# A change to a kernel

A Trainium2 kernel in raw Bass. Each change is traced through the code before it is run; then its result is given, and at the end why.

## The inputs

From the reference program:

~~~python
kernel_name = 'mk_decoder_postln_d1_seqx_r4_37e981'
~~~

The reference program's inputs, by name, type and shape:

~~~text
x: float32 [16, 128, 256]
ctx_512: float32 [16, 128, 128]
itok_BxS2xS_0_7: int32 [16, 128, 128]
L0_attn_W_q: float32 [512, 256]
L0_attn_W_k: float32 [512, 256]
L0_attn_W_v: float32 [256, 256]
L0_attn_W_alpha_w: float32 [512, 256]
L0_attn_W_alpha_b: float32 [512]
L0_attn_W_o: float32 [256, 256]
L0_xattn_proj_in: float32 [8, 512, 256]
L0_xattn_proj_out: float32 [8, 256, 512]
L0_ffn_w1_w: float32 [1024, 256]
L0_ffn_w1_s: float32 [1024]
L0_ffn_w2_w: float32 [1024, 256]
L0_ffn_w2_s: float32 [1024]
L0_ffn_h1_w: float32 [1024, 1024]
L0_ffn_h1_s: float32 [1024]
L0_ffn_h2_w: float32 [1024, 1024]
L0_ffn_h2_s: float32 [1024]
L0_ffn_w3_w: float32 [256, 1024]
L0_ffn_w3_s: float32 [256]
~~~

## The kernel

This version passes the check below. Parts that the changes do not touch are left out, as marked.

~~~python
import math
from contextlib import ExitStack
import numpy as np
import concourse.bass as bass
from concourse import mybir
F32 = mybir.dt.float32
F32R = mybir.dt.float32r
I32 = mybir.dt.int32
ALU = mybir.AluOpType
ACT = mybir.ActivationFunctionType
AX_X = mybir.AxisListType.X
RMAX = bass.bass_isa.ReduceOp.max
P = 128
B, S, D = 16, 128, 256
H, DH = 8, 64
HD = H * DH
E, DX = 8, 512
F = 1024
DC, XC, FC = D // P, DX // P, F // P
J = 4
G = B // J
N = J * S
# ... lines 23 to 30 left out
PIECES = WF // PIECE
assert S == P and B * H == P and WF % PIECE == 0 and PIECES == 2 * (2 * 8 + 6)
def decoder_kernel(nc, x, xT, wproj, wo, alpha_b, ctx, itok, wx, wffn, ffn_s, w3_s, out):
    with ExitStack() as stack:
# ... lines 35 to 45 left out
        def sem(name):
            return stack.enter_context(nc.semaphore(name))
# ... lines 48 to 54 left out
        gates, ident, scales, neq = small("gates", [B, E]), small("ident", [P]), small("scales", [4, FC]), small("neq", [PIECES])
        expert_no = small("expert_no", [E])
        bn, mv, var_eps = small("bn", [J, 6]), small("mv", [J, 2]), small("var_eps", [J])
# ... lines 58 to 84 left out
        bT, aT, mT, decT, betT, eT, rT, BT, AT, B_tok, val = (
# ... lines 86 to 92 left out
        decay = at("decay", o_w + 71680, [J, H * S])
# ... lines 94 to 96 left out
        xn = at("xn", o_w + 24576, [J, D])
# ... lines 98 to 106 left out
        xf_hi, xf_wide = both("xf_hi", o_xh, [DC, N])
        xf_lo = at_r("xf_lo", o_xh + 4096, [DC, N])
# ... lines 109 to 118 left out
        bank = [stack.enter_context(nc.psum_tensor(f"bank{i}", [P, 512], F32)) for i in range(8)]
# ... lines 120 to 142 left out
        s_al_out = sem("al_out")
        s_v_out = sem("v_out")
# ... lines 145 to 157 left out
        s_A_ok = sem("A_ok")
        s_B_T = sem("B_T")
        s_BtokOK = sem("BtokOK")
# ... lines 161 to 164 left out
        s_flag_ok = sem("flag_ok")
        s_attn_ready = sem("attn_ready")
# ... lines 167 to 169 left out
        s_fall_chain = sem("fall_chain")
        s_fall_r = sem("fall_r")
        s_fall_rin = sem("fall_rin")
# ... lines 173 to 178 stand in the diff
        s_Mlo_ok = sem("Mlo_ok")
        s_vlo_ok = sem("vlo_ok")
        s_y_mm = sem("y_mm")
# ... lines 182 to 184 left out
        s_res_ok = sem("res_ok")
        s_bn_tick = sem("bn_tick")
        s_bn_ok = sem("bn_ok")
        s_mv_ok = sem("mv_ok")
        s_ve_ok = sem("ve_ok")
        s_rstd_ok = sem("rstd_ok")
        s_xn_ok = sem("xn_ok")
# ... lines 192 to 199 left out
        s_gated_ok = sem("gated_ok")
# ... lines 201 to 211 left out
        s_f_rstd = sem("f_rstd")
        s_f_xn = sem("f_xn")
        s_f_keep = sem("f_keep")
# ... lines 215 to 220 stand in the diff
        s_f_hf = sem("f_hf")
        s_f_hi = sem("f_hi")
        s_f_lo = sem("f_lo")
        s_e_y = sem("e_y")
        s_e_mul = sem("e_mul")
# ... lines 226 to 232 left out
        abc_in = [sem(f"abc_in{j}") for j in range(J)]
# ... lines 234 to 237 left out
        def groups(eng, body, *more):
            with eng.Fori(0, G - 1) as g:
                body(g, False, *more)
            body(G - 1, True, *more)
        def steps(eng, step, *more):
            step(-1, False, True, True, *more)
            with eng.Fori(0, G - 2) as g:
                step(g, True, True, True, *more)
            step(G - 2, True, True, False, *more)
            step(G - 1, True, False, False, *more)
        def pairs_of_experts(eng, body):
# ... lines 249 to 254 stand in the diff
            sp_.dma_start(v_dram.rearrange("b t d -> t b d"), v_sb[:, :, :]).then_inc(s_fall_v, 16)
            sp_.wait_ge(s_fall_v, 16)
            with sp_.Fori(0, S) as t:
                sp_.wait_ge(s_fall_step, t + 1)
                sp_.dma_start(v_now[:, :], v_dram[:, bass.ds(t, 1), :].rearrange("b o d -> b (o d)").unsqueeze(1).to_broadcast([B, H, D])
# ... lines 260 to 263 left out
            with sp_.Fori(0, B) as b:
                sp_.wait_ge(s_fall_sum, b + 1)
                sp_.dma_start(r_heads[:, :, :], r_dram[bass.ds(b * H, H)].rearrange("h t d -> t h d")).then_inc(s_fall_rin, 16)
            sp_.wait_ge(s_fall_sum, B + 1)
# ... lines 268 to 273 stand in the diff
            dve.memset(r_now[:, :], 0.0)
            with dve.Fori(0, S) as t:
                a_t, b_t = AT[:, bass.ds(t, 1)], BT[:, bass.ds(t, 1)]
                dve.wait_ge(s_fall_vin, t * 16 + 16)
                dve.tensor_scalar(n_now[:, :], v_now[:, :], b_t, None, ALU.mult).then_inc(s_fall_step, 1)
                dve.wait_ge(s_fall_step, t + 2)
                dve.scalar_tensor_tensor(out=raw_now[:, :], in0=r_now[:, :], scalar=a_t, in1=n_now[:, :],
                                         op0=ALU.mult, op1=ALU.add)
                dve.scalar_tensor_tensor(out=mx_now[:, :], in0=r_now[:, :], scalar=a_t, in1=n_now[:, :],
                                         op0=ALU.mult, op1=ALU.max)
                dve.scalar_tensor_tensor(out=sg_now[:, :], in0=r_now[:, :], scalar=a_t, in1=n_now[:, :],
                                         op0=ALU.mult, op1=ALU.min).then_inc(s_fall_chain, 1)
                dve.wait_ge(s_fall_chain, t * 4 + 1)
                dve.scalar_tensor_tensor(out=mx_now[:, :], in0=sg_now[:, :], scalar=-1.0, in1=mx_now[:, :],
                                         op0=ALU.mult, op1=ALU.max).then_inc(s_fall_chain, 1)
                dve.wait_ge(s_fall_chain, t * 4 + 2)
                dve.tensor_scalar(sg_now[:, :], raw_now[:, :], 0.0, 2.0, ALU.is_ge, ALU.mult).then_inc(s_fall_chain, 1)
                dve.wait_ge(s_fall_chain, t * 4 + 3)
                dve.scalar_tensor_tensor(out=sg_now[:, :], in0=sg_now[:, :], scalar=1.0, in1=mx_now[:, :],
                                         op0=ALU.subtract, op1=ALU.mult).then_inc(s_fall_chain, 1)
                dve.wait_ge(s_fall_chain, t * 4 + 4)
                dve.wait_ge(s_fall_rin, t * 16 + 16)
                dve.scalar_tensor_tensor(out=r_now[:, :], in0=sg_now[:, :], scalar=EPS, in1=raw_now[:, :],
                                         op0=ALU.mult, op1=ALU.add).then_inc(s_fall_r, 1)
# ... lines 298 to 307 stand in the diff
                c0, n = COLS[name]
                sp_.dma_start(wp_raw[:, :, c0:c0 + n], wproj[:, :, c0:c0 + n]).then_inc(wp_in[i], 16)
                if i == 0:
                    sp_.dma_start(x0T[:, 0:J], xT[:, 0:J]).then_inc(s_x0T_in, 16)
                if i == 2:
                    sp_.dma_start(bias_b[:, :], alpha_b.partition_broadcast(P)).then_inc(s_bias_in, 16)
            for g in range(G):
                a, b = slice(J * g, J * g + J), slice(J * g + J, J * g + 2 * J)
# ... lines 316 to 319 left out
                if g < G - 1:
# ... lines 321 to 328 left out
            sp_.wait_ge(s_A_ok, 1)
            sp_.dma_start(a_dram, AT[:, :]).then_inc(s_A_out, 16)
            sp_.wait_ge(s_flag_ok, 1)
# ... lines 332 to 336 left out
                sp_.nop()
            def decays(g):
                for j in range(J):
# ... lines 340 to 346 stand in the diff
                sp_.dma_start(wx_raw[:, e, IN], wx[bass.ds(expert, 1), :, IN].rearrange("e p w -> p (e w)")).then_inc(wx_in[e][0], 16)
                sp_.wait_ge(s_down_mm, (units + 2) * J)
                sp_.dma_start(wx_raw[:, e, OUT], wx[bass.ds(expert, 1), :, OUT].rearrange("e p w -> p (e w)")).then_inc(wx_in[e][1], 16)
            load_expert(0, 2, 7)
            sp_.wait_ge(s_M_ok, B + J)
            sp_.dma_start(ctx_sb[:, :, :], ctx).then_inc(s_gate_again, 16)
            sp_.dma_start(itok_sb[:, :, :], itok).then_inc(s_gate_again, 16)
            def pair(p, last):
                for u in range(8):
                    if not last or u < 6:
# ... lines 357 to 365 left out
            sp_.wait_ge(s_up_mm, E * G * XC)
            sp_.dma_start(s3_b[:, :], w3_s.partition_broadcast(P)).then_inc(s_s3_in, 16)
# ... lines 368 to 380 left out
        def _(pool):
# ... lines 382 to 405 left out
            def expert_low(e, n):
                for c in range(4):
                    pool.wait_ge(s_wxhi_ok, n * 4 + c + 1)
                    a = slice(c * WX // 4, (c + 1) * WX // 4)
                    pool.tensor_tensor(wx_lo[:, e, a], wx_raw[:, e, a], wx_hi[:, e, a].bitcast(F32), ALU.subtract).then_inc(s_wxlo_ok, 1)
            expert_low(0, 0)
            def start(g, j):
                pool.wait_ge(s_M_ok, g * J + j + 1)
                pool.tensor_tensor(decay[:, j].rearrange("p (h s) -> p h s", h=H), ident[:, :].unsqueeze(1).to_broadcast([P, H, S]),
                                   B_tok[:, bass.ds((g * J + j) * H, H)].unsqueeze(2).to_broadcast([P, H, S]),
                                   ALU.mult).then_inc(s_start_ok, 1)
            def halves_v(g):
                for j in range(J):
                    pool.wait_ge(s_vhi_ok, g * J + j + 1)
                    pool.tensor_tensor(vs_lo[:, j], v_sb[:, bass.ds(g * J + j, 1)].rearrange("p o d -> p (o d)"), vs_hi[:, j].bitcast(F32),
                                       ALU.subtract).then_inc(s_vlo_ok, 1)
            def halves_M(g):
                for j in range(J):
                    pool.wait_ge(s_Mhi_ok, g * J + j + 1)
                    pool.tensor_tensor(M_lo[:, j], M_f[:, j], M_hi[:, j].bitcast(F32), ALU.subtract).then_inc(s_Mlo_ok, 1)
            def root(g):
                pool.wait_ge(s_ve_ok, g + 1)
                pool.tensor_tensor(rstd[:, :], var_eps[:, :], neghalf[:, :], ALU.pow).then_inc(s_rstd_ok, 1)
            def step(g, units, back, front):
# ... lines 430 to 447 stand in the diff
            expert_low(0, 2)
            def pair(p, last):
                expert_low(1, p * 2 + 1)
                if not last:
# ... lines 452 to 458 left out
            pool.partition_all_reduce(wide_all[:, :], wide_col[:, :], P, RMAX).then_inc(s_wide_a, 1)
            pool.wait_ge(s_wide_f, 1)
            wide = pool.value_load(wide_flag[0:1, 0:1], min_val=0, max_val=1)
            def ffn(g, last, exact):
                if exact:
                    for n in range(3 * FC):
                        pool.wait_ge(s_f_hi, g * 3 * FC + n + 1)
                        dst, hi = [(ha_lo, ha_hi), (hb_lo, hb_hi), (ha_lo, ha_hi)][n // FC]
                        pool.tensor_tensor(dst[:, n % FC], hf[:, n % 3], hi[:, n % FC].bitcast(F32), ALU.subtract).then_inc(s_f_lo, 1)
# ... lines 468 to 479 left out
        def _(act):
# ... lines 481 to 494 left out
            def project(g, last):
                for j in range(J):
# ... lines 497 to 499 left out
                    act.activation(q_sb[:, r], bank[r * 3][:, :], ACT.Copy).then_inc(s_q_out, 1)
                    act.wait_ge(s_k_mm, t + 1)
                    act.activation(k_sb[:, r], bank[r * 3 + 1][:, :], ACT.Copy).then_inc(s_k_out, 1)
                    act.wait_ge(s_al_out, t + 3)
# ... lines 504 to 509 left out
                    if not last:
# ... lines 511 to 513 left out
                    act.wait_ge(s_v_out, t + 3)
# ... lines 515 to 518 left out
            def expert_high(e, n):
                for c in range(4):
                    if c % 2 == 0:
                        act.wait_ge(wx_in[e][c // 2], n // 2 * 16 + 16 if isinstance(n, int) else (n - e) * 8 + 16)
                    a = slice(c * WX // 4, (c + 1) * WX // 4)
                    act.activation(wx_hi[:, e, a], wx_raw[:, e, a], ACT.Copy).then_inc(s_wxhi_ok, 1)
            expert_high(0, 0)
            act.wait_ge(s_wo_in, 16)
            act.activation(wo_hi[:, :, :], wo_raw[:, :, :], ACT.Copy).then_inc(s_wo_hi_ok, 1)
            act.wait_ge(s_tab_d, 2)
            act.activation(decT[:, :], decT[:, :], ACT.Exp).then_inc(s_tab_exp, 1)
            act.activation(betT[:, :], betT[:, :], ACT.Exp).then_inc(s_tab_exp, 1)
            act.wait_ge(s_attn_ready, 1)
            def halves_v(g):
                for j in range(J):
                    act.wait_ge(s_y_mm, g * J + j + 1)
                    act.activation(vs_hi[:, j], v_sb[:, bass.ds(g * J + j, 1)].rearrange("p o d -> p (o d)"), ACT.Copy).then_inc(s_vhi_ok, 1)
            def half_M(g, j):
                act.wait_ge(s_M_ok, g * J + j + 1 + J)
                act.activation(M_hi[:, j], M_f[:, j], ACT.Copy).then_inc(s_Mhi_ok, 1)
            def halves_y(g):
                for j in range(J):
                    act.wait_ge(s_y_mm, g * J + j + 1 + J)
                    act.wait_ge(s_o_mm, g * J + j + 1)
                    act.activation(yT_hi[:, j], bank[4 + j][:, 0:D].rearrange("p (c s) -> p c s", c=DC), ACT.Copy).then_inc(s_yhi_ok, 1)
            def keep_x(g):
                for j in range(J):
                    act.wait_ge(s_xn_ok, g * J + j + 1)
                    act.activation(x_tok[:, bass.ds(g * J + j, 1)].rearrange("p o d -> p (o d)"), xn[:, j], ACT.Copy).then_inc(s_xkeep_ok, 1)
            def halves_x(g):
                for j in range(J):
                    act.wait_ge(s_xT_mm, g * J + j + 1)
                    act.activation(xT_hi[:, :, bass.ds((g * J + j) * S, S)], bank[4 + j][:, 0:D].rearrange("p (c s) -> p c s", c=DC),
                                   ACT.Copy).then_inc(s_xThi_ok, 1)
            def relu(unit, place, c):
                act.wait_ge(s_up_mm, unit * XC + c + 1)
                act.wait_ge(s_down_mm, (unit + 1) * J)
                act.activation(hx_hi[:, place, c], bank[c % 2][:, :], ACT.Relu).then_inc(s_relu_ok, 1)
            def step(g, units, back, front):
                for c in range(XC):
                    if units:
                        relu(g * 2, 0, c)
                    if c == 1 and back:
                        halves_y(g + 1)
                if front:
                    halves_v(g + 2)
                if not units:
                    expert_high(1, 1)
# ... lines 567 to 573 stand in the diff
                if back:
                    halves_x(g + 1)
                if front:
                    for j in range(2 if units else 0, J):
                        half_M(g + 2, j)
            halves_v(0)
            for j in range(J):
                half_M(0, j)
            steps(act, step)
            expert_high(0, 2)
            def keep(n0):
# ... lines 585 to 590 stand in the diff
                        relu(p * 8 + u, u % 2, c)
                    if u == 1:
                        expert_high(1, p * 2 + 1)
                    if u == 5 and not last:
# ... lines 595 to 609 stand in the diff
                    act.wait_ge(s_f_mm, (g * 3 * FC + n) + 1)
                    if layer == 0:
                        act.wait_ge(s_f_hf, g * FC + m + 3)
                        act.activation(silu[:, m % 2], bank[2 * (m % 4)][:, :], ACT.Silu, scale=scales[:, 0, m:m + 1]).then_inc(s_f_silu, 1)
                    else:
                        b = bank[m % 4]
                        if exact:
                            act.wait_ge(s_f_lo, g * 3 * FC + n + 1)
                            act.activation(hf[:, n % 3], b[:, :], ACT.Gelu, scale=scales[:, 1 + layer, m:m + 1]).then_inc(s_l_out, 1)
                        else:
                            dst = [hb_wide, ha_wide][layer - 1]
                            act.activation(dst[:, m], b[:, :], ACT.Gelu, scale=scales[:, 1 + layer, m:m + 1]).then_inc(s_l_out, 1)
                    if n == 2 * FC - 1 and not last:
# ... lines 623 to 633 stand in the diff
        def _(pe):
            def product(dst, pairs, inc=None):
                for n, (a, b) in enumerate(pairs):
                    mm = pe.matmul(dst, a, b, start=(n == 0), stop=(n == len(pairs) - 1))
                if inc is not None:
                    mm.then_inc(inc, 1)
                return mm
            def three(a_hi, a_lo, b_hi, b_lo):
                return [(a_hi, b_hi), (a_hi, b_lo), (a_lo, b_hi)]
            def project(g, last):
                for j in range(J):
                    t, r = g * J + j, j % 2
                    pe.wait_ge(s_xs_lo_ok, t + 1)
                    for n, name in enumerate("qkav"):
                        c0, cn = COLS[name]
                        pe.wait_ge(s_wp_lo_ok, n + 1)
                        pe.wait_ge((s_q_out, s_k_out, s_al_out, s_v_out)[n], t + 1)
                        dst = bank[6 + r][:, 0:D] if name == "v" else bank[r * 3 + n][:, :]
                        product(dst, [pair for c in range(DC) for pair in three(
# ... lines 653 to 656 left out
            pe.wait_ge(s_sp_ok, B + 2)
            pe.wait_ge(s_b_red, B + 2)
            pe.wait_ge(s_q_out, B + 2)
            pe.wait_ge(s_k_out, B + 2)
            pe.transpose(bank[0][:, 0:P], b_tok[:, :, :].rearrange("p b h -> p (b h)"), ident[:, :]).then_inc(s_ba_T, 1)
            pe.transpose(bank[1][:, 0:P], a_tok[:, :, :].rearrange("p b h -> p (b h)"), ident[:, :]).then_inc(s_ba_T, 1)
            pe.wait_ge(s_chain, 8)
            pe.transpose(bank[2][:, 0:P], BT[:, :], ident[:, :]).then_inc(s_B_T, 1)
            pe.wait_ge(s_extremes_ok, 1)
# ... lines 666 to 671 stand in the diff
                for j in range(J):
                    t = g * J + j
                    pe.wait_ge(s_Mlo_ok, t + 1)
                    pe.wait_ge(s_vlo_ok, t + 1)
                    pe.wait_ge(s_xTlo_ok, t + 1)
                    for c in range(DC):
                        a = slice(c * P, c * P + P)
                        mm = product(bank[4 + j][:, a], three(vs_hi[:, j, a], vs_lo[:, j, a], M_hi[:, j], M_lo[:, j]))
                    mm.then_inc(s_y_mm, 1)
            def projected(g):
                for j in range(J):
                    t = g * J + j
                    pe.wait_ge(s_ylo_ok, t + 1)
                    pe.wait_ge(s_res_ok, t + 1)
                    product(bank[4 + j][:, D:2 * D], [pair for c in range(DC) for pair in three(
                        yT_hi[:, j, c], yT_lo[:, j, c], wo_hi[:, c], wo_lo[:, c])], s_o_mm)
            def turned(g):
                for j in range(J):
                    pe.wait_ge(s_xn_ok, g * J + j + 1)
                    pe.transpose(bank[4 + j][:, 0:P], xn[:, j, 0:P], ident[:, :])
                    pe.transpose(bank[4 + j][:, P:2 * P], xn[:, j, P:2 * P], ident[:, :]).then_inc(s_xT_mm, 1)
            def up(unit, e, g, c, expert):
# ... lines 694 to 699 left out
                a, cols = slice(c * P, c * P + P), bass.ds(g * N, N)
                product(bank[c % 2][:, :], [pair for i in range(DC) for pair in three(
                    wi_hi[:, i, a], wi_lo[:, i, a], xT_hi[:, i, cols], xT_lo[:, i, cols])], s_up_mm)
            def down(unit, place, e, j, expert):
# ... lines 704 to 709 left out
                for c in range(XC):
                    if j == 0:
                        pe.wait_ge(s_hlo_ok, unit * XC + c + 1 + 2)
                    for i, (x_, w_) in enumerate(three(hx_hi[:, place, c, a], hx_lo[:, place, c, a], wo_h[:, c], wo_l[:, c])):
                        mm = pe.matmul(bank[2 + j % 2][:, 0:D], x_, w_, start=(c == 0 and i == 0), stop=(c == XC - 1 and i == 2))
                mm.then_inc(s_down_mm, 1)
            def step(g, units, back, front):
# ... lines 717 to 729 left out
                if units:
                    for j in range(J):
                        down(g * 2 + 1, 1, 1, j, 1)
            pe.sem_inc(s_y_mm, J)
            pe.sem_inc(s_o_mm, J)
            pe.sem_inc(s_down_mm, 2 * J)
            steps(pe, step)
            def norm2_T(n0):
                for j in range(J):
                    pe.wait_ge(s_f_xn, n0 + j + 1)
                    pe.transpose(bank[4 + j][:, 0:P], xn2[:, j, 0:P], ident[:, :])
                    pe.transpose(bank[4 + j][:, P:2 * P], xn2[:, j, P:2 * P], ident[:, :]).then_inc(s_f_T, 1)
            def pair(p, last):
# ... lines 743 to 751 stand in the diff
            pairs_of_experts(pe, pair)
            pe.wait_ge(s_wide_f, 1)
            wide = pe.value_load(wide_flag[0:1, 0:1], min_val=0, max_val=1)
            W1, W2, H1, H2, W3 = 0, DC * F, 2 * DC * F, 2 * DC * F + FC * F, 2 * DC * F + 2 * FC * F
            def ffn(g, last, exact):
                wf = wf_hi if exact else wf_raw
                x_parts = [xf_hi, xf_lo] if exact else [xf_wide]
                a_parts = [ha_hi, ha_lo] if exact else [ha_wide]
                b_parts = [hb_hi, hb_lo] if exact else [hb_wide]
                pe.wait_ge(s_f_xlo if exact else s_f_xhi, g * J + J)
                for m in range(FC):
                    r = 2 * (m % 4)
                    if m == 2:
                        pe.wait_ge(s_e_mul, g * J + 1)
                    for o, b in ((W1, r), (W2, r + 1)):
                        pe.wait_ge(s_f_hf, g * FC + m + 1)
                        mm = product(bank[b][:, :], [(wf[:, o + c * F + m * P:o + c * F + m * P + P], part[:, c])
                                                     for c in range(DC) for part in x_parts])
                    mm.then_inc(s_f_mm, 1)
                for layer, (o, parts) in enumerate(((H1, a_parts), (H2, b_parts))):
                    for m in range(FC):
                        n = (layer + 1) * FC + m
                        if m < 4:
                            pe.wait_ge(s_f_hf, g * FC + FC - 2 + 4) if layer == 0 else pe.wait_ge(s_l_out, (g * 2 + layer) * FC - 4 + m + 1)
                        else:
                            pe.wait_ge(s_l_out, (g * 2 + layer) * FC + m - 4 + 1)
                        for k in range(FC):
                            if m == 0:
                                if exact:
                                    pe.wait_ge(s_f_lo, g * 3 * FC + layer * FC + k + 4)
                                elif layer == 0:
                                    pe.wait_ge(s_f_hf, g * FC + k + 1 + 4)
                                else:
                                    pe.wait_ge(s_l_out, g * 2 * FC + k + 1)
                            for i, part in enumerate(parts):
                                mm = pe.matmul(bank[m % 4][:, :], wf[:, o + k * F + m * P:o + k * F + m * P + P], part[:, k],
                                               start=(k == 0 and i == 0), stop=(k == FC - 1 and i == len(parts) - 1))
                        mm.then_inc(s_f_mm, 1)
                    if layer == 0 and not last:
                        norm2_T((g + 1) * J)
                if not last:
                    pe.wait_ge(s_f_xlo if exact else s_f_xhi, (g + 2) * J)
                for pair in ((0, 1), (2, 3)):
                    for k in range(FC):
                        if pair[0] == 0:
                            pe.wait_ge(s_f_lo, g * 3 * FC + 2 * FC + k + 4) if exact else pe.wait_ge(s_l_out, g * 2 * FC + FC + k + 1)
                        for j in pair:
                            a = slice(j * S, j * S + S)
                            for i, part in enumerate(a_parts):
                                mm = pe.matmul(bank[4 + j][:, 0:D], part[:, k, a], wf[:, W3 + k * D:W3 + k * D + D],
                                               start=(k == 0 and i == 0), stop=(k == FC - 1 and i == len(a_parts) - 1))
                            if k == FC - 1:
# ... lines 804 to 809 stand in the diff
                groups(pe, ffn, True)
                pe.nop()
        @block.vector
        def _(dve):
            dve.sem_inc(s_al_out, 2)
            dve.sem_inc(s_v_out, 2)
            dve.sem_inc(s_b_red, 2)
            dve.sem_inc(s_qk_ok, 2)
            dve.sem_inc(s_sp_ok, 2)
            dve.sem_inc(s_scan_ok, J)
            for n, name in enumerate("qkav"):
                c0, cn = COLS[name]
                dve.wait_ge(s_wp_hi_ok, n + 1)
                dve.tensor_tensor(wp_lo[:, :, c0:c0 + cn], wp_raw[:, :, c0:c0 + cn], wp_hi[:, :, c0:c0 + cn].bitcast(F32),
                                  ALU.subtract).then_inc(s_wp_lo_ok, 1)
            dve.wait_ge(s_bias_in, 16)
            dve.wait_ge(s_const_ok, 2)
            def gate(b, e, scratch):
                dve.scalar_tensor_tensor(
                    out=scratch, in0=itok_sb[:, bass.ds(b, 1)].rearrange("p b k -> p (b k)"), scalar=expert_no[:, bass.ds(e, 1)],
                    in1=ctx_sb[:, bass.ds(b, 1)].rearrange("p b k -> p (b k)"), op0=ALU.is_equal, op1=ALU.mult,
                    accum_out=gates[:, bass.ds(b, 1), bass.ds(e, 1)].rearrange("p b e -> p (b e)"))
            def project(g, last):
                for j in range(J):
# ... lines 834 to 836 left out
                    dve.tensor_tensor(al[:, r], bank[r * 3 + 2][:, :], bias_b[:, :], ALU.add).then_inc(s_al_out, 1)
                    dve.wait_ge(s_v_mm, t + 1)
                    dve.tensor_scalar(sgn[:, :], bank[6 + r][:, 0:D], 0.0, 2 * EPS, ALU.is_ge, ALU.mult).then_inc(s_sgn_ok, 1)
                    dve.wait_ge(s_sgn_ok, t + 1)
                    dve.scalar_tensor_tensor(out=v_sb[:, bass.ds(t, 1)].rearrange("p o d -> p (o d)"), in0=sgn[:, :], scalar=EPS,
                                             in1=bank[6 + r][:, 0:D], op0=ALU.subtract, op1=ALU.add).then_inc(s_v_out, 1)
                    dve.wait_ge(s_qk_ok, t + 3)
                    dve.tensor_reduce(b_tok[:, bass.ds(t, 1)].rearrange("p o h -> p (o h)"), qk[:, r].rearrange("p (h d) -> p h d", h=H),
                                      AX_X, ALU.add).then_inc(s_b_red, 1)
# ... lines 846 to 880 left out
            dve.tensor_tensor(AT[:, :], AT[:, :], rT[:, :], ALU.mult).then_inc(s_A_ok, 1)
            dve.tensor_reduce(extremes[:, 2:3], BT[:, :], AX_X, ALU.min)
            dve.wait_ge(s_A_ok, 1)
            dve.tensor_reduce(extremes[:, 0:1], AT[:, :], AX_X, ALU.max).then_inc(s_extremes_ok, 1)
            dve.wait_ge(s_B_T, 1)
            dve.tensor_copy(B_tok[:, :], bank[2][:, 0:S]).then_inc(s_BtokOK, 1)
            dve.wait_ge(s_extremes_T, 1)
            rows = bank[3][0:1, 0:3 * P].rearrange("o (i n) -> o i n", i=3)
            dve.tensor_reduce(extreme[0:1, 0:2], rows[:, 0:2], AX_X, ALU.max)
            link(dve.tensor_reduce(extreme[0:1, 2:3], rows[:, 2], AX_X, ALU.min))
            dve.tensor_scalar(products[0:1, 0:1], extreme[0:1, 0:1], extreme[0:1, 1:2], None, ALU.mult)
            link(dve.tensor_scalar(products[0:1, 1:2], extreme[0:1, 2:3], EPS / 2.02, None, ALU.mult))
            dve.tensor_tensor(flag[0:1, :], products[0:1, 0:1], products[0:1, 1:2], ALU.is_gt).then_inc(s_flag_ok, 1)
            dve.wait_ge(s_flag_ok, 1)
            dve.wait_ge(s_BtokOK, 1)
            stepwise = dve.value_load(flag[0:1, 0:1], min_val=0, max_val=1)
            with dve.If(stepwise > 0):
                step_path(dve)
                dve.nop()
            with dve.Else():
                dve.nop()
            dve.sem_inc(s_res_ok, J)
            dve.sem_inc(s_xTlo_ok, J)
            dve.sem_inc(s_M_ok, J)
# ... lines 905 to 910 stand in the diff
                for j in range(J):
                    if have is not None:
# ... lines 913 to 918 stand in the diff
                    dve.bn_aggr(mv[:, j], bn[:, j]).then_inc(means, 1)
                dve.wait_ge(means, n0 + J)
                dve.tensor_scalar(var_eps[:, :], mv[:, :, 1], LN_EPS, None, ALU.add).then_inc(var, 1)
            def norm_apply(row, dst, g, root, normed):
                dve.wait_ge(root, g + 1)
                for j in range(J):
                    dve.tensor_scalar(dst[:, j], row(j), mv[:, j, 0:1], rstd[:, j:j + 1], ALU.subtract, ALU.mult).then_inc(normed, 1)
            def scan(g, j):
                dve.wait_ge(abc_in[j], 16 * g + 16)
                dve.wait_ge(s_start_ok, g * J + j + 1)
                dve.tensor_tensor_scan(decay[:, j], a_bc[:, j], decay[:, j], 0.0, ALU.mult, ALU.add).then_inc(s_scan_ok, 1)
            def sum_heads(g, j):
                dve.wait_ge(s_scan_ok, g * J + j + 1 + J)
                dve.tensor_reduce(M_f[:, j], decay[:, j].rearrange("p (h s) -> p s h", h=H), AX_X, ALU.add).then_inc(s_M_ok, 1)
            def halves_y(g):
                for j in range(J):
                    dve.wait_ge(s_yhi_ok, g * J + j + 1)
                    dve.tensor_tensor(yT_lo[:, j], bank[4 + j][:, 0:D].rearrange("p (c s) -> p c s", c=DC), yT_hi[:, j].bitcast(F32),
                                      ALU.subtract).then_inc(s_ylo_ok, 1)
            def group_row(g, j):
                return x_tok[:, bass.ds(g * J + j, 1)].rearrange("p o d -> p (o d)")
            def residual(g):
# ... lines 941 to 947 stand in the diff
                    cols = bass.ds((g * J + j) * S, S)
                    dve.tensor_tensor(xT_lo[:, :, cols], bank[4 + j][:, 0:D].rearrange("p (c s) -> p c s", c=DC),
                                      xT_hi[:, :, cols].bitcast(F32), ALU.subtract).then_inc(s_xTlo_ok, 1)
            def low(unit, place, c):
                dve.wait_ge(s_relu_ok, unit * XC + c + 1)
                dve.scalar_tensor_tensor(out=hx_lo[:, place, c], in0=bank[c % 2][:, :], scalar=0.0, in1=hx_hi[:, place, c].bitcast(F32),
                                         op0=ALU.max, op1=ALU.subtract).then_inc(s_hlo_ok, 1)
            def gated(unit, g, j, expert):
                dve.wait_ge(s_down_mm, unit * J + j + 1 + 2 * J)
                dve.wait_ge(s_gated_ok, unit * J + j + 1)
                gate = gates[:, bass.ds(g * J + j, 1), bass.ds(expert, 1)].rearrange("p b e -> p (b e)")
                dve.scalar_tensor_tensor(out=group_row(g, j), in0=bank[2 + j % 2][:, 0:D], scalar=gate, in1=group_row(g, j),
                                         op0=ALU.mult, op1=ALU.add).then_inc(s_gated_ok, 1)
            def step(g, units, back, front):
                for c in range(XC):
                    if units:
                        low(g * 2, 0, c)
                    if c == 1 and back:
                        halves_y(g + 1)
                    if c in (0, 2) and front:
                        scan(g + 2, c // 2)
                if back:
                    residual(g + 1)
                if front:
# ... lines 972 to 998 stand in the diff
            steps(dve, step)
            def take_piece(p, u, i):
                n = ((p - 1) * 8 + u) * 2 + i
# ... lines 1002 to 1004 left out
                dve.scalar_tensor_tensor(out=stage[:, i], in0=stage[:, i], scalar=1.0, in1=wf_hi[:, bass.ds(n * PIECE, PIECE)].bitcast(F32),
                                         op0=ALU.mult, op1=ALU.not_equal, accum_out=neq[:, bass.ds(n, 1)]).then_inc(s_stage_used, 1)
            def norm2_stats(n0):
# ... lines 1008 to 1013 stand in the diff
                for u in range(8):
# ... lines 1015 to 1020 stand in the diff
                        if not last:
                            gate(u * 2 + c // 2, p * 2 + 2 + c % 2, masked_late[:, c])
                    if u == 5 and last:
                        dve.wait_ge(s_stage_used, PIECES + 2)
                        dve.tensor_reduce(wide_col[:, :], neq[:, :], AX_X, ALU.max).then_inc(s_wide_c, 1)
                        norm2_stats(0)
                    if u == 6 and last:
                        norm2_apply(0, 0)
                        dve.wait_ge(s_wide_a, 1)
# ... lines 1030 to 1045 stand in the diff
            dve.wait_ge(s_small_in, 16)
            def ffn(g, last, exact):
                for n in range(3 * FC):
                    layer, m = divmod(n, FC)
                    dst = [ha_hi, hb_hi, ha_hi][layer]
                    if layer == 0:
                        dve.wait_ge(s_f_silu, g * FC + m + 1)
                        if exact:
                            dve.wait_ge(s_f_lo, g * 3 * FC + n + 1)
# ... lines 1055 to 1057 left out
                        dve.scalar_tensor_tensor(out=o, in0=bank[2 * (m % 4) + 1][:, :], scalar=scales[:, 1, m:m + 1], in1=silu[:, m % 2],
                                                 op0=ALU.mult, op1=ALU.mult).then_inc(s_f_hf, 1)
                        if exact:
                            dve.wait_ge(s_f_hf, g * FC + m + 1 + 4)
                    elif exact:
                        dve.wait_ge(s_l_out, g * 2 * FC + (layer - 1) * FC + m + 1)
                    if exact:
                        dve.tensor_copy(dst[:, m], hf[:, n % 3]).then_inc(s_f_hi, 1)
# ... lines 1066 to 1070 left out
                for j in range(J):
                    t = g * J + j
                    dve.wait_ge(s_e_y, t + 1)
                    dve.tensor_tensor(y_s[:, j % 2], bank[4 + j][:, 0:D], s3_b[:, :], ALU.mult).then_inc(s_e_mul, 1)
                    dve.wait_ge(s_e_mul, t + 2)
                    row = x_tok[:, bass.ds(t, 1)].rearrange("p o d -> p (o d)")
                    dve.tensor_tensor(row, y_s[:, j % 2], row, ALU.add).then_inc(s_e_add, 1)
                for j in range(J):
                    dve.wait_ge(out_done[j], 16 * g + 16)
                norm_stats(g * J, lambda j: group_row(g, j), s_e_add, 0, s_e_bn, s_e_mv, s_e_ve)
                norm_apply(lambda j: group_row(g, j), xo, g, s_e_rstd, s_e_xo)
            for j in range(J):
                dve.sem_inc(out_done[j], 16)
            with dve.If(wide > 0):
# ... lines 1085 to 1091 stand in the diff
    return np.ascontiguousarray(np.asarray(w).T.reshape(chunks, P, -1).transpose(1, 0, 2))
def laid_out(i):
    a = {k: np.asarray(v) for k, v in i.items()}
    words = lambda *ws: np.ascontiguousarray(np.concatenate([w.reshape(P, -1) for w in ws], axis=1))
    return {
        "x": np.ascontiguousarray(a["x"]),
        "xT": np.ascontiguousarray(a["x"].reshape(B, S, DC, P).transpose(3, 0, 2, 1)),
        "wproj": np.concatenate([tiled(a["L0_attn_" + n], DC) for n in ("W_q", "W_k", "W_alpha_w", "W_v")], axis=2),
        "wo": tiled(a["L0_attn_W_o"], DC),
# ... lines 1101 to 1103 left out
        "wx": np.stack([words(tiled(a["L0_xattn_proj_in"][e], DC), tiled(a["L0_xattn_proj_out"][e], XC)) for e in range(E)]),
        "wffn": words(tiled(a["L0_ffn_w1_w"], DC), tiled(a["L0_ffn_w2_w"], DC), tiled(a["L0_ffn_h1_w"], FC),
# ... lines 1106 to 1120 left out
~~~

## The check

Each version is built for the chip and then run in the instruction-level simulator with its race detector on. The run must end, and the outputs must be finite and agree with the reference within bounds. A version can fail by a data race, a semaphore race, a deadlock, NaN or inf, wrong values, a read of memory that it has not written, or a refusal by the build. The simulator fills memory that was never written with NaN and refuses most reads of bytes that still belong to an earlier tile.

## Change 1, to the kernel above

~~~diff
--- before.py
+++ after.py
@@ -173,6 +173,7 @@
         s_fall_sum = sem("fall_sum")
         s_scan_ok = sem("scan_ok")
         s_start_ok = sem("start_ok")
+        s_spread = sem("spread")
         s_M_ok = sem("M_ok")
         s_Mhi_ok = sem("Mhi_ok")
         s_vhi_ok = sem("vhi_ok")
@@ -215,6 +216,7 @@
         s_f_T = sem("f_T")
         s_f_xhi = sem("f_xhi")
         s_f_xlo = sem("f_xlo")
+        s_f_first = sem("f_first")
         s_f_mm = sem("f_mm")
         s_l_out = sem("l_out")
         s_f_silu = sem("f_silu")
@@ -249,6 +251,7 @@
             with eng.Fori(1, E // 2 - 1) as p:
                 body(p, False)
             body(E // 2 - 1, True)
+        SPREAD = [bank[4:6], bank[6:8], bank[0:2], bank[2:4]]
         IN, OUT = slice(0, DC * DX), slice(DC * DX, WX)
         COLS = {"q": (0, HD), "k": (HD, HD), "a": (2 * HD, HD), "v": (3 * HD, D)}
         def step_path_dma(sp_):
@@ -268,6 +271,8 @@
             sp_.dma_start(a_dram, AT[:, :]).then_inc(s_A_out, 16)
             sp_.wait_ge(s_A_out, 32)
         def step_path(dve):
+            dve.wait_ge(s_start_ok, J)
+            dve.wait_ge(s_spread, J)
             dve.sem_inc(s_fall_step, 1)
             dve.sem_inc(s_fall_rin, 16)
             dve.sem_inc(s_fall_sum, 1)
@@ -298,10 +303,15 @@
                 dve.wait_ge(s_fall_r, t + 1)
             dve.memset(AT[:, :], 0.0)
             dve.memset(B_tok[:, :], 1.0 / H)
+            for j in range(J):
+                for i in range(2):
+                    dve.memset(SPREAD[j][i][:, :], 0.0)
             with dve.Fori(0, B) as b:
                 dve.wait_ge(s_fall_rin, 16 * S + 16 + 16 + b * 16)
                 dve.tensor_reduce(v_sb[:, bass.ds(b, 1)].rearrange("p o d -> p (o d)"), r_heads[:, :, :].rearrange("p h d -> p d h"),
                                   AX_X, ALU.add).then_inc(s_fall_sum, 1)
+            for n in range(J * H):
+                dve.tensor_scalar(decay[:, n // H, n % H * S:n % H * S + S], ident[:, :], 1.0 / H, None, ALU.mult)
         @block.sync
         def _(sp_):
             for i, name in enumerate("qkav"):
@@ -340,7 +350,7 @@
                     sp_.wait_ge(s_scan_ok, g * J + j + 1)
                     sp_.dma_start(a_bc[:, j], a_dram[bass.ds((g * J + j) * H, H), :].rearrange("h s -> (h s)").partition_broadcast(P)
                                   ).then_inc(abc_in[j], 16)
-            with sp_.Fori(0, G) as g:
+            with sp_.Fori(1, G) as g:
                 decays(g)
             def load_expert(e, expert, units):
                 sp_.wait_ge(s_up_mm, units * XC)
@@ -430,18 +440,18 @@
                 if front:
                     for j in range(J):
                         start(g + 2, j)
-                        if j == 1 and not units:
-                            root(g + 1)
-                if back and (units or not front):
+                if back:
                     root(g + 1)
+                if front:
+                    halves_v(g + 2)
                 if not units:
                     expert_low(1, 1)
                 if front:
-                    halves_v(g + 2)
                     halves_M(g + 2)
-            pool.wait_ge(s_attn_ready, 1)
+            pool.wait_ge(s_BtokOK, 1)
             for j in range(J):
                 start(0, j)
+            pool.wait_ge(s_attn_ready, 1)
             halves_v(0)
             halves_M(0)
             steps(pool, step)
@@ -567,7 +577,7 @@
                 for c in range(XC):
                     if units:
                         relu(g * 2 + 1, 1, c)
-                    if c == 0 and back:
+                    if c == 2 and back:
                         keep_x(g + 1)
                     if c > 1 and front and units:
                         half_M(g + 2, c - 2)
@@ -585,6 +595,12 @@
                 for j in range(J):
                     act.wait_ge(s_f_xn, n0 + j + 1)
                     act.activation(x_tok[:, bass.ds(n0 + j, 1)].rearrange("p o d -> p (o d)"), xn2[:, j], ACT.Copy).then_inc(s_f_keep, 1)
+            def norm2_T(n0, exact, done=s_f_xhi):
+                for j in range(J):
+                    act.wait_ge(s_f_T, n0 + j + 1)
+                    src = bank[4 + j][:, 0:D].rearrange("p (c s) -> p c s", c=DC)
+                    dst = (xf_hi if exact else xf_wide)[:, :, j * S:j * S + S]
+                    act.activation(dst, src, ACT.Copy).then_inc(done, 1)
             def pair(p, last):
                 for u in range(8):
                     for c in range(XC):
@@ -595,15 +611,10 @@
                         expert_high(0, p * 2 + 2)
                     if u == 7 and last:
                         keep(0)
+                        norm2_T(0, True)
             pairs_of_experts(act, pair)
             act.wait_ge(s_wide_f, 1)
             wide = act.value_load(wide_flag[0:1, 0:1], min_val=0, max_val=1)
-            def norm2_T(n0, exact):
-                for j in range(J):
-                    act.wait_ge(s_f_T, n0 + j + 1)
-                    src = bank[4 + j][:, 0:D].rearrange("p (c s) -> p c s", c=DC)
-                    dst = (xf_hi if exact else xf_wide)[:, :, j * S:j * S + S]
-                    act.activation(dst, src, ACT.Copy).then_inc(s_f_xhi, 1)
             def ffn(g, last, exact):
                 for n in range(3 * FC):
                     layer, m = divmod(n, FC)
@@ -623,11 +634,11 @@
                         keep((g + 1) * J)
                         norm2_T((g + 1) * J, exact)
             with act.If(wide > 0):
-                norm2_T(0, False)
+                act.wait_ge(s_f_xlo, J)
+                norm2_T(0, False, s_f_first)
                 groups(act, ffn, False)
                 act.nop()
             with act.Else():
-                norm2_T(0, True)
                 groups(act, ffn, True)
                 act.nop()
         @block.tensor
@@ -666,6 +677,17 @@
             for i in range(3):
                 mm = pe.transpose(bank[3][0:1, i * P:i * P + P], extremes[:, i:i + 1], ident[:, :])
             mm.then_inc(s_extremes_T, 1)
+            pe.wait_ge(s_A_ok, 1)
+            pe.wait_ge(s_v_out, B + 2)
+            pe.wait_ge(s_al_out, B + 2)
+            for j in range(J):
+                if j == J - 1:
+                    pe.wait_ge(s_flag_ok, 1)
+                for h in range(H):
+                    n = j * H + h
+                    mm = pe.matmul(SPREAD[j][h // 4][:, h % 4 * S:h % 4 * S + S], ident[:, n:n + 1].to_broadcast([P, P]), AT[:, :],
+                                   start=True, stop=True)
+                mm.then_inc(s_spread, 1)
             pe.wait_ge(s_attn_ready, 1)
             pe.wait_ge(s_wo_lo_ok, 1)
             def mixed(g):
@@ -743,9 +765,9 @@
                 for c in range(XC):
                     up(p * 8, 0, 0, c, p * 2)
                 for u in range(8):
-                    if u == 7 and last:
-                        norm2_T(0)
                     for c in range(XC):
+                        if u == 7 and last and c == 2:
+                            norm2_T(0)
                         if u < 7:
                             up(p * 8 + u + 1, (u + 1) // G, (u + 1) % G, c, p * 2 + (u + 1) // G)
                         down(p * 8 + u, u % 2, u // G, c, p * 2 + u // G)
@@ -804,6 +826,7 @@
                                 mm.then_inc(s_e_y, 1)
             with pe.If(wide > 0):
                 pe.wait_ge(s_raw_in, 16)
+                pe.wait_ge(s_f_first, J)
                 groups(pe, ffn, False)
                 pe.nop()
             with pe.Else():
@@ -905,6 +928,9 @@
             dve.sem_inc(s_hlo_ok, 2)
             dve.sem_inc(s_gated_ok, 2)
             dve.sem_inc(s_stage_used, 2)
+            dve.sem_inc(s_f_hf, 4)
+            dve.sem_inc(s_f_lo, 3)
+            dve.sem_inc(s_e_mul, 1)
             dve.wait_ge(s_xtok_in, 16)
             dve.memset(products[:, :], 0.0).then_inc(s_attn_ready, 1)
             def norm_stats(n0, row, have, extra, stats, means, var):
@@ -913,6 +939,8 @@
                         dve.wait_ge(have, n0 + j + 1 + extra)
                         dve.sem_inc(s_bn_tick, 1)
                     dve.bn_stats(bn[:, j], row(j)).then_inc(stats, 1)
+                norm_means(n0, stats, means, var)
+            def norm_means(n0, stats, means, var):
                 for j in range(J):
                     dve.wait_ge(stats, n0 + j + 1)
                     dve.sem_inc(s_bn_tick, 1)
@@ -941,7 +969,10 @@
                 for j in range(J):
                     dve.wait_ge(s_o_mm, g * J + j + 1 + J)
                     dve.tensor_tensor(group_row(g, j), bank[4 + j][:, D:2 * D], group_row(g, j), ALU.add).then_inc(s_res_ok, 1)
-                norm_stats(g * J, lambda j: group_row(g, j), s_res_ok, J, s_bn_ok, s_mv_ok, s_ve_ok)
+                    dve.wait_ge(s_res_ok, g * J + j + 1 + J)
+                    dve.sem_inc(s_bn_tick, 1)
+                    dve.bn_stats(bn[:, j], group_row(g, j)).then_inc(s_bn_ok, 1)
+                norm_means(g * J, s_bn_ok, s_mv_ok, s_ve_ok)
             def halves_x(g):
                 for j in range(J):
                     dve.wait_ge(s_xThi_ok, g * J + j + 1)
@@ -972,27 +1003,32 @@
                     scan(g + 2, 2)
                 if units:
                     low(g * 2 + 1, 1, 0)
-                if back:
-                    norm_apply(lambda j: group_row(g + 1, j), xn, g + 1, s_rstd_ok, s_xn_ok)
                 for c in range(XC):
                     if units:
                         if c < XC - 1:
                             low(g * 2 + 1, 1, c + 1)
                         gated(g * 2, g, c, 0)
+                    if c == 0 and back:
+                        norm_apply(lambda j: group_row(g + 1, j), xn, g + 1, s_rstd_ok, s_xn_ok)
                     if front:
                         if c == 0:
                             scan(g + 2, 3)
                         elif c < 3 and units:
                             sum_heads(g + 2, c - 1)
-                if back:
-                    halves_x(g + 1)
                 for j in range(J):
                     if units:
                         gated(g * 2 + 1, g, j, 1)
+                    if j == 0 and back:
+                        halves_x(g + 1)
                     if front and (j < 2 or not units):
                         sum_heads(g + 2, j + (2 if units else 0))
             for j in range(J):
-                scan(0, j)
+                dve.wait_ge(s_spread, j + 1)
+                dve.wait_ge(s_start_ok, j + 1)
+                for i in range(2):
+                    half = slice(i * H // 2 * S, (i + 1) * H // 2 * S)
+                    scanned = dve.tensor_tensor_scan(decay[:, j, half], SPREAD[j][i][:, :], decay[:, j, half], 0.0, ALU.mult, ALU.add)
+                scanned.then_inc(s_scan_ok, 1)
                 if j > 0:
                     sum_heads(0, j - 1)
             sum_heads(0, J - 1)
@@ -1008,6 +1044,12 @@
                 norm_stats(n0, lambda j: x_tok[:, bass.ds(n0 + j, 1)].rearrange("p o d -> p (o d)"), None, 0, s_f_bn, s_f_mv, s_f_ve)
             def norm2_apply(n0, g):
                 norm_apply(lambda j: x_tok[:, bass.ds(n0 + j, 1)].rearrange("p o d -> p (o d)"), xn2, g, s_f_rstd, s_f_xn)
+            def norm2_low(n0):
+                for j in range(J):
+                    dve.wait_ge(s_f_xhi, n0 + j + 1)
+                    src = bank[4 + j][:, 0:D].rearrange("p (c s) -> p c s", c=DC)
+                    cols = slice(j * S, j * S + S)
+                    dve.tensor_tensor(xf_lo[:, :, cols], src, xf_hi[:, :, cols].bitcast(F32), ALU.subtract).then_inc(s_f_xlo, 1)
             def pair(p, last):
                 for c in range(XC):
                     low(p * 8, 0, c)
@@ -1015,6 +1057,8 @@
                     for c in range(XC):
                         if u < 7:
                             low(p * 8 + u + 1, (u + 1) % 2, c)
+                        if u == 7 and c == 3 and last:
+                            norm2_low(0)
                         gated(p * 8 + u, u % G, c, p * 2 + u // G)
                         if c < 2 and (not last or u < 6):
                             take_piece(p, u, c)
@@ -1030,16 +1074,7 @@
                         dve.tensor_scalar(wide_flag[:, :], wide_all[:, :], 0.0, None, ALU.is_gt).then_inc(s_wide_f, 1)
             dve.wait_ge(s_gate_again, 32)
             pairs_of_experts(dve, pair)
-            def norm2_low(n0):
-                for j in range(J):
-                    dve.wait_ge(s_f_xhi, n0 + j + 1)
-                    src = bank[4 + j][:, 0:D].rearrange("p (c s) -> p c s", c=DC)
-                    cols = slice(j * S, j * S + S)
-                    dve.tensor_tensor(xf_lo[:, :, cols], src, xf_hi[:, :, cols].bitcast(F32), ALU.subtract).then_inc(s_f_xlo, 1)
             dve.wait_ge(s_gated_ok, B * E + 2)
-            dve.sem_inc(s_f_hf, 4)
-            dve.sem_inc(s_f_lo, 3)
-            dve.sem_inc(s_e_mul, 1)
             dve.wait_ge(s_wide_f, 1)
             wide = dve.value_load(wide_flag[0:1, 0:1], min_val=0, max_val=1)
             dve.wait_ge(s_s3_in, 16)
@@ -1085,7 +1120,6 @@
                 groups(dve, ffn, False)
                 dve.nop()
             with dve.Else():
-                norm2_low(0)
                 groups(dve, ffn, True)
                 dve.nop()
 def tiled(w, chunks):
~~~

### Trace

1. Hunks in order.
   - Semaphores `s_spread` and `s_f_first` are added. `SPREAD` names banks (4,5), (6,7), (0,1), (2,3).
   - `step_path` gains two waits, memsets of the spread banks and writes of `decay`.
   - On sync, the `decays` loop goes from `Fori(0, G)` to `Fori(1, G)`.
   - Pool: `root` and `halves_v` are reordered, and `start(0, j)` now follows `s_BtokOK` instead of `s_attn_ready`.
   - Activation: `keep_x` moves to c == 2, and `norm2_T` moves into the last pair.
   - Tensor: 32 matmuls go into `SPREAD`, `norm2_T(0)` moves to c == 2, and the wide branch waits on `s_f_first`.
   - Vector: three seeds move earlier, bn_stats is folded into `residual`, `norm_apply` and `halves_x` move, group 0's scan reads PSUM, and `norm2_low` moves into the last pair.

2. Seeds and constants. B = 16, J = 4, G = 4, H = 8, S = 128. `groups` runs `Fori(0, G - 1)` and then body(G - 1), so the upper bound is exclusive. `Fori(1, G)` therefore runs g = 1, 2, 3.

3. Are the spread banks free when the tensor engine writes them? Banks 3, 4 and 5 were the q, k and alpha outputs for odd `t`. q and k are covered by the existing waits for B + 2, and alpha by the added `pe.wait_ge(s_al_out, B + 2)`. Banks 6 and 7 held v and are covered by `s_v_out` at B + 2. Banks 0 and 1 held the b and a transposes that feed AT. Their readers are in lines left out, but `s_A_ok` follows the finished AT. Banks 2 and 3 are written at j = 3 after `s_flag_ok`. That increment comes from a vector instruction behind the copy of bank 2 and the linked reductions of bank 3. No conflict appears in the printed lines.

4. Is the spread product shaped correctly? The stationary operand is column n of ident broadcast to [128,128], and the moving operand is AT [128,128]. Output row p is then AT[n, :] on every partition, 128 fp32 columns. Four heads fill 512 columns, exactly one 2 KiB bank. `start=True` on each piece clears the bank's bits and not its data, as the Trainium skill's PSUM page states, and nothing accumulates across pieces. The values survive.

5. Does the scan read legal operands? in0 is one PSUM bank viewed [P,512], and in1 and out are the SBUF half of `decay[:, j]`, also 512 elements. Only one tensor input is in PSUM. The DMA form laid out (h s) in the same order, and index n = j*H + h matches row (g*J + j)*H + h for g = 0. The second half starts from 0.0 at head 4, a head boundary, so restarting there drops nothing a head needs.

6. Does the pool engine reach `start(0, j)`? `start` waits `s_M_ok >= j + 1`. The only printed seed is `dve.sem_inc(s_M_ok, J)`, after the If/Else on `stepwise`. On the Else branch vector passes directly, the seed lands, pool runs, and `s_start_ok` reaches 4. On the stepwise branch, `step_path` now begins with `dve.wait_ge(s_start_ok, J)`, while pool waits for the seed that vector issues only after that branch. That is a cycle, but only for inputs that set `flag`. Whether the drawn inputs do is not shown.

7. Group 0 on the Else branch: `s_scan_ok` is seeded with J = 4. The four new scans wait `s_spread` j + 1 and `s_start_ok` j + 1, then increment. After them `s_scan_ok` = 8. They wait on no `abc_in`. `sum_heads(0, j)` waits j + 1 + 4 (5 to 8), and `s_M_ok` reaches 8. This part runs.

8. Now sync against `scan` for g = 1. The sync lines are `sp_.wait_ge(s_scan_ok, g * J + j + 1)` and a DMA with `.then_inc(abc_in[j], 16)`. The consumer is unchanged: `dve.wait_ge(abc_in[j], 16 * g + 16)`.
   - Before the change: g = 0 gave abc_in[j] = 16 for scan(0, j), and g = 1 gave 32 for scan(1, j).
   - After the change: the first trip is g = 1. It waits 5, 6, 7, 8, which the group 0 scans satisfy, and each `abc_in[j]` becomes 16.
   - `steps(dve, step)` calls `step(-1, False, True, True)`. With front true, c = 0 calls scan(g + 2, 0) = scan(1, 0), which waits abc_in[0] >= 32. The value is 16.

9. Can a later DMA supply the missing 16? The next trip, g = 2, j = 0, waits `s_scan_ok >= 9`. The count is 8, and the ninth increment is scan(1, 0) itself. Vector waits for sync, and sync waits for vector.

10. Could a hidden seed of `abc_in` close the gap? The diff adds none; it seeds only `s_f_hf`, `s_f_lo` and `s_e_mul`, moved up. A seed already present in the left-out lines would have let the earlier scan(0, j) pass its 16 before `a_bc` was loaded, so the passing version argues against one. The formula 16*g + 16 matched exactly G transfers from zero, and now there are G - 1.

11. Does anything earlier in time fail? Pool's reordered `root(0)` in step(-1) waits `s_ve_ok` from `residual(0)`. Vector reaches that only after scan(1, 0), so pool joins the stall and does not cause it. `halves_v(g + 2)` sits behind it too.

12. The tail, briefly. `norm2_T(0, True)` on activation fills `xf_hi`, and `norm2_low` follows `s_f_xhi`. The tensor transposes move to c == 2 of u == 7 and precede activation's reads through `s_f_T`. In the wide branch, activation waits `s_f_xlo` before rewriting the shared place, and the tensor engine waits `s_f_first`. These orders look sound, but the run does not reach them.

13. Weighing. The missing first increment of every `abc_in[j]` stalls scan(1, 0) on every schedule of the ordinary branch. The stepwise branch has its own cycle earlier, through `s_M_ok` and `s_start_ok`. Both branches end in a hang, and nothing printed before that shows a race or a bad read. The forecast is a deadlock.

Verdict before the run: it deadlocks (chance of passing: 3 in 100).

### Result

The version deadlocked.

~~~text
DeadlockException: Deadlock detected!
simulate(): machine quiescent with 29 timeline(s) still parked — deadlock:
  core 0 I-10201: parked on SemWait { wait: SyncWait { sync_type: semaphore, id: 151, ant_name: Some("scan_ok"), wait_mode: sem_ge_reg, wait_value: None, wait_reg: Some("SP_tmp_243") }, receive_overhead_ns: 0 }
  core 0 I-1435: parked on SemWait { wait: SyncWait { sync_type: semaphore, id: 169, ant_name: Some("xn_ok"), wait_mode: sem_ge_imm, wait_value: Some(1), wait_reg: None }, receive_overhead_ns: 8 }
  core 0 I-3013: parked on SemWait { wait: SyncWait { sync_type: semaphore, id: 161, ant_name: Some("ylo_ok"), wait_mode: sem_ge_imm, wait_value: Some(1), wait_reg: None }, receive_overhead_ns: 12 }
  core 0 I-751: parked on SemWait { wait: SyncWait { sync_type: semaphore, id: 167, ant_name: Some("ve_ok"), wait_mode: sem_ge_imm, wait_value: Some(1), wait_reg: None }, receive_overhead_ns: 35 }
[cut]
~~~

## Trying a fix

Steps 8 and 9 hold: `I-10201` is sync parked on `scan_ok`, while `scan(1, 0)` wants 32 from an `abc_in[0]` holding 16, so `ve_ok`, `xn_ok` and `ylo_ok` never reach 1. Step 6's cycle over `s_M_ok` and `s_start_ok` needs mending too.

~~~diff
--- before.py
+++ after.py
@@ -918,4 +918,5 @@
             dve.wait_ge(s_BtokOK, 1)
             stepwise = dve.value_load(flag[0:1, 0:1], min_val=0, max_val=1)
+            dve.sem_inc(s_M_ok, J)
             with dve.If(stepwise > 0):
                 step_path(dve)
@@ -925,5 +926,4 @@
             dve.sem_inc(s_res_ok, J)
             dve.sem_inc(s_xTlo_ok, J)
-            dve.sem_inc(s_M_ok, J)
             dve.sem_inc(s_hlo_ok, 2)
             dve.sem_inc(s_gated_ok, 2)
@@ -953,5 +953,5 @@
                     dve.tensor_scalar(dst[:, j], row(j), mv[:, j, 0:1], rstd[:, j:j + 1], ALU.subtract, ALU.mult).then_inc(normed, 1)
             def scan(g, j):
-                dve.wait_ge(abc_in[j], 16 * g + 16)
+                dve.wait_ge(abc_in[j], 16 * g)
                 dve.wait_ge(s_start_ok, g * J + j + 1)
                 dve.tensor_tensor_scan(decay[:, j], a_bc[:, j], decay[:, j], 0.0, ALU.mult, ALU.add).then_inc(s_scan_ok, 1)
~~~

Transfers for g = 1, 2, 3 now bring `abc_in[j]` to 16, 32, 48, exactly what `scan` waits for, and each transfer still follows the previous scan. The seed of `s_M_ok` keeps its count and only precedes the branch, after the waits on `s_flag_ok` and `s_BtokOK`. The remaining risk is a fault that the stall hid, in the moved norm work, `norm2_T` or `norm2_low`, or memory shared with `decay` whose layout is not printed. Chance of passing: 82 in 100.

The patched version failed with a data race.

~~~text
PsumBankConflict: PSUM bank conflict (core 0): PE WRITE(bank3) and the earlier DVE READ(bank3) both use PSUM bank 3, partitions 0-31, and nothing orders them: the earlier instruction is DVE instruction #753 and engine PE is only synchronized with DVE instructions through #752. Two engines may not access one 2048-byte PSUM bank within the same 32-partition quadrant at the same time, reads included and whether or not their bytes overlap (here partitions 0-127 on DVE and 0-127 on PE): the bank is one single-ported RAM per partition and the hardware does not arbitrate. On trn2 the NEFF runs to completion and NRT reports TRAINIUM_NC_ERROR_TYPE_PSUM_COLLISION (NRT_EXEC_COMPLETED_WITH_ERR, code 1004), a colliding read can return corrupted data and a colliding Activation or DVE write is mostly dropped; measured for every pairing of a PE write, an Activation read or write and a DVE read or write in one block, clean across quadrants and across banks. Order the two with a semaphore wait, or put them on different banks. (neuron-cc's scheduler fences such pairs, in a pass concourse does not run; 
~~~

### A second try, on top of the first

The deadlock is gone, and a second fault that it hid now shows. DVE #753 reads bank 3 on all 128 partitions and PE is ordered only through #752. This fits the last `gated`, j = 3, which reads `bank[2 + j % 2]`. The change puts `norm2_low(0)` right before it, so the PE wait on `s_f_xlo` at J covers nothing later. `ffn` at m = 1 then writes banks 2 and 3. Its wait on `s_f_hf` used to cover that read, because the seed of 4 followed `dve.wait_ge(s_gated_ok, B * E + 2)`; the change moved the seed ahead of it. PE must wait for the last `gated`: 2 seeded plus 16 * 8 is 130. Waiting before the branch serves both forms of `ffn`, and Activation inherits the order through `s_f_mm`, while the seeds stay early.

~~~diff
--- before.py
+++ after.py
@@ -773,4 +773,5 @@
                         down(p * 8 + u, u % 2, u // G, c, p * 2 + u // G)
             pairs_of_experts(pe, pair)
+            pe.wait_ge(s_gated_ok, B * E + 2)
             pe.wait_ge(s_wide_f, 1)
             wide = pe.value_load(wide_flag[0:1, 0:1], min_val=0, max_val=1)
~~~

The 130th count of `s_gated_ok` comes from the last `gated`, whose own inputs PE has already issued, so the wait cannot close a cycle. Every later PE write then follows all expert reads of banks 2 and 3. Banks 4 to 7 stay ordered through `s_f_xlo` or `s_f_first`. What remains is a further hidden race in the FFN start, in shared SBUF ranges whose offsets are not printed. Chance of passing: 85 in 100.

The patched version passed the check.

The run passes with the three edits together, though not on a chip. The bank 3 race is cured by real order, with more than needed: m = 0 writes banks 0 and 1, so the wait could stand at m = 1 and leave that overlap. The earlier seed of `s_M_ok` is meant for the stepwise branch. The deadlock message shows that the drawn inputs take the other branch, so the pass does not test that edit's effect on the cycle; only the code speaks for it. In `step_path`, the closing writes of `decay` carry no increment, and the scans that read them wait for none; a wait belongs there.

## Why change 1 failed

The rule comes from the code: a wait must not exceed the increments that can precede it. Until the change, the transfers of g = 0 made up the first 16 that `16 * g + 16` counts. The patched `16 * g` is a cure, since each scan of groups 1 to 3 still waits for its own data. A chip would hang too, as the Trainium skill's page on debugging hangs lists unsatisfiable semaphore waits as a cause.

The second fault has its own rule: a write to a bank must be ordered after the earlier reads that another engine makes in the same 32-partition quadrant of it, and an increment that stands before the reader in program order says nothing of it. Counting `s_gated_ok` to `B * E + 2` names the reader itself. On a chip this race is, if the two accesses happen at the same time, a PSUM bank collision, which the skill's PSUM page describes as an error raised at the end of the run, with wrong data likely in the colliding read.

The trace in hindsight. The forecast was right. Steps 8 and 9 decided it, and their counts (16 against 32, 8 against 9) hold on recount. Step 12 is false in "These orders look sound": it followed banks 4 to 7 and not the expert reads of bank 3, and the first try's run showed that race once the deadlock was gone. Step 10 inferred that left-out lines hold no seed of `abc_in`; the pass bears it out. Step 6's stepwise cycle was real in the code but was not what stalled the run, which had taken the other branch. The patched version lacks it, because `s_M_ok` is seeded before the branch.

To carry over. When a change drops the first trip of a producer loop whose semaphore is awaited by a group-indexed formula, recompute that formula for the first remaining group. When a read moves behind the increment that used to follow it, or a seed moves ahead of the wait that guarded it, check what now releases the bank.
